# A change to a kernel

A Trainium2 kernel in raw Bass. Each change is traced through the code before it is run; then its result is given, and at the end why.

## The inputs

From the reference program:

~~~python
kernel_name = 'mk_prb_d1_jaxref_r8_953e90'
~~~

The reference program's inputs, by name, type and shape:

~~~text
L0_attn_x: float32 [8, 512, 128]
L0_attn_Wq: float32 [128, 128]
L0_attn_bq: float32 [128]
L0_attn_Wk: float32 [128, 128]
L0_attn_bk: float32 [128]
L0_attn_Wv: float32 [128, 128]
L0_attn_bv: float32 [128]
L0_attn_Wpos: float32 [128, 128]
L0_attn_Wf: float32 [128, 128]
L0_attn_bf: float32 [128]
L0_attn_u: float32 [16, 8]
L0_attn_v: float32 [16, 8]
L0_attn_gamma: float32 [128]
L0_attn_beta: float32 [128]
L0_ffn_W13: float32 [8, 128, 688]
L0_ffn_W2: float32 [8, 344, 128]
L0_ffn_Wr: float32 [128, 8]
~~~

## The kernel

This version passes the check below.

~~~python
from contextlib import ExitStack
import concourse.bass as bass
from concourse import mybir
ALU = mybir.AluOpType
ACT = mybir.ActivationFunctionType
AX = mybir.AxisListType
F32 = mybir.dt.float32
F16 = mybir.dt.float16
ds = bass.ds
P = 128
EPS = 1e-5
TOPK = 2
def build(nc, x, Wq, bq, Wk, bk, Wv, bv, Wpos, Wf, bf, u, v, gamma, beta, W13, W2, Wr, peT, ident, sel, tri, out):
    B, S, D = x.shape
    H, HD = u.shape
    E, F, _ = W2.shape
    T = S // P
    GH = 4
    NG = H // GH
    N = B * NG
    U = GH * T
    FT = -(-F // P)
    FW = [min(P, F - P * f) for f in range(FT)]
    NU = B * E // N
    SCALE = 1.0 / float(D) ** 0.5
    SLOT = P // GH
    assert D == P and S == T * P and SLOT == 4 * HD and NU == 2 and E == 8 and NG == 4
    HIDDEN_AT = {1: (0, 0), 3: (0, 1), 5: (0, 2), 7: (1, 0), 10: (1, 1), 12: (1, 2)}
    DOWN_AT = {0: (1, (0, 1)), 1: (1, (2, 3)), 8: (0, (0, 1)), 9: (0, (2, 3))}
    with ExitStack() as ctx:
        def sb(name, shape, dt=F32):
            return ctx.enter_context(nc.sbuf_tensor(name, shape, dt))
        def sem(name):
            return ctx.enter_context(nc.semaphore(name))
        scratch = nc.dram_tensor("scratch", [GH, S * (S + 1)], F32).ap()
        acc = sb("acc", [P, B, T, D])
        xnT = sb("xnT", [P, 2, B, S], F16)
        quT = sb("quT", [P, 2, B, S], F16)
        qvT = sb("qvT", [P, 2, B, S], F16)
        kT = sb("kT", [P, 2, B, S], F16)
        heads = sb("heads", [P, N, U * HD])
        vv = heads[:, :, :].bitcast(F16).rearrange("p n (c g k d) -> p n c g k d", c=T, g=GH, k=2)
        w13 = sb("w13", [P, 2, E, 2 * F], F16)
        w2 = sb("w2", [P, 2, E, FT, D], F16)
        pall = sb("pall", [P, NG, S], F16)
        idf = sb("idf", [P, P])
        selb = sb("selb", [P, 2, 2, NG, P], F16)
        cw = sb("cw", [P, B * T, E])
        wf_sb = sb("wf_sb", [P, D])
        sums = sb("sums", [P, 2, U])
        rs = sb("rs", [P, U])
        nmax = sb("nmax", [P, U])
        bdr = sb("bdr", [P, GH, T, S])
        bdw = sb("bdw", [P, 2, T, S + 1])
        qus = sb("qus", [P, S], F16)
        qvs = sb("qvs", [P, S], F16)
        ks = sb("ks", [P, S], F16)
        ps = sb("ps", [P, S], F16)
        PTh = sb("PTh", [P, 2, S], F16)
        PTl = sb("PTl", [P, 2, S], F16)
        tmp = sb("tmp", [P, U, HD])
        ob = sb("ob", [P, U * 2 * HD])
        hb = sb("hb", [P, 2, S])
        hh = sb("hh", [P, FT, S], F16)
        hl = sb("hl", [P, FT, S], F16)
        bank = [ctx.enter_context(nc.psum_tensor(f"bank{i}", [P, 512], F32)) for i in range(8)]
        ac_ps, y_ps, bd_ps, tp_ps, x1_ps, x3_ps, misc = bank[0], bank[1], bank[2], bank[3:5], bank[5], bank[6], bank[7]
        bdr_f = bdr[:, :, :, :].rearrange("p a t s -> p (a t s)")
        xn1 = bdr_f[:, 0:2 * S].rearrange("p (r t d) -> p r t d", r=2, t=T)
        xn2 = bdr_f[:, 2 * S:4 * S].rearrange("p (r t d) -> p r t d", r=2, t=T)
        x2T = bdr_f[:, 4 * S:6 * S].rearrange("p (r s) -> p r s", r=2)
        bdw_f = bdw[:, :, :, :].rearrange("p a t s -> p (a t s)")
        wstage = bdw_f[:, 0:2 * 2 * F].rearrange("p (r f) -> p r f", r=2)
        w2stage = bdw_f[:, 4 * F:4 * F + 2 * FT * D].rearrange("p (r f d) -> p r f d", r=2, f=FT)
        Sb_f = bdr_f[:, 6 * S:8 * S]
        wq_sb, wk_sb, wv_sb, wp_sb = (Sb_f[:, i * D:(i + 1) * D] for i in range(4))
        pe_sb = Sb_f[:, 4 * D:4 * D + S]
        Pb_f = bdr_f[:, 8 * S:10 * S]
        rows = Pb_f[0:7, 0:D]
        bv_bc = Pb_f[:, D:2 * D]
        bf_bc = Pb_f[:, 2 * D:3 * D]
        cols = Pb_f[:, 3 * D:3 * D + 8]
        wr_f = Pb_f[:, 3 * D + 8:3 * D + 8 + E]
        mv1 = Pb_f[:, 3 * D + 32:3 * D + 32 + 2 * T].rearrange("p (t k) -> p t k", k=2)
        mv2 = Pb_f[:, 3 * D + 48:3 * D + 48 + 2 * T].rearrange("p (t k) -> p t k", k=2)
        st6 = Pb_f[:, 3 * D + 64:3 * D + 64 + 6 * T].rearrange("p (t k) -> p t k", k=6)
        sd1 = Pb_f[:, 3 * D + 96:3 * D + 96 + T]
        sd2 = Pb_f[:, 3 * D + 104:3 * D + 104 + T]
        rd1 = Pb_f[:, 3 * D + 112:3 * D + 112 + T]
        rd2 = Pb_f[:, 3 * D + 120:3 * D + 120 + T]
        tri_sb = Pb_f[:, 4 * D:4 * D + E * E].rearrange("p (e j) -> p e j", j=E)
        BT = B * T
        lg = Pb_f[:, 5 * D:5 * D + BT * E].rearrange("p (i e) -> p i e", e=E)
        wr_h = qus[:, 0:E]
        wr_l = qus[:, E:2 * E]
        pT_h, pT_l = qvs[:, :], ks[:, :]
        mx = hb[:, 0, 0:BT]
        den = hb[:, 0, 64:64 + BT]
        rden = hb[:, 0, 128:128 + BT]
        rank = hb[:, 1, 0:BT * E].rearrange("p (i e) -> p i e", e=E)
        cmp1 = bdr_f[:, 0:BT * E * E].rearrange("p (i e j) -> p i e j", e=E, j=E)
        cmp2 = bdw_f[:, 0:BT * E * E].rearrange("p (i e j) -> p i e j", e=E, j=E)
        aT = bdr[:, 0, 0:2, :]
        def j_ring(su, f):
            return (FT * su + f) % 2
        def v_part(b, c, k):
            return vv[:, ds(b * NG, NG), c, :, k, :] if not isinstance(b, int) else vv[:, b * NG:(b + 1) * NG, c, :, k, :]
        def v_rows(c):
            return hb[:, 0, c * D:(c + 1) * D].rearrange("p (n g d) -> p n g d", n=NG, g=GH)
        RA = 3
        LT, LL, LV = 2, 3, 4
        names = """v_hi v_lo thi oc ou c_in w_in0 w_in1 x_in w13_hi w13_lo w2_hi w2_lo
            rowsT cols_c cols_s wr_hi wr_lo p_mm p_hi p_lo p_rep p_all mask
            st ag ve sd rd nrm1 st2 ag2 ve2 sd2 rd2 nrm2 accd x1T xhi xlo x2Tm x2Tc qkv qu_hi qv_hi k_hi qu_lo qv_lo k_lo v_c lgm lgc
            route ex selq cwd
            zc qrep krep vrep qus_r ks_r qvs_r ps_r
            ac bd bdev ttr ex_d t te pv rsd oev x13 thd a_d h_d hhi hlo y accs
            met gath fT fTc fy fo""".split()
        s = {n: sem(n) for n in names}
        s_bdw = [sem("bd_written0"), sem("bd_written1")]
        s_bdr = [sem(f"bd_read{g}") for g in range(GH)]
        s_out = sem("out_written")
        s_w = [s["w_in0"], s["w_in1"]]
        NCONST = 17
        block = ctx.enter_context(nc.Block())
        def ge(eng, name, value):
            if isinstance(value, int) and value < 1:
                return
            eng.wait_ge(s[name] if isinstance(name, str) else name, value)
        def met(eng):
            eng.sem_inc(s["met"], 1)
        def hi_lo_terms(n):
            return [(0, 0), (0, 1), (1, 0), (1, 1)][:n]
        @block.sync
        def _(sp):
            sp.dma_start(acc[:, :, :, :].rearrange("p b t d -> p b (t d)"),
                         x.rearrange("b (p t) d -> p b (t d)", t=T)).then_inc(s["x_in"], 16)
            for r, a in enumerate((bq, bk, u, v, gamma, beta)):
                a1 = a.rearrange("h d -> (h d)") if len(a.shape) == 2 else a
                sp.dma_start(rows[r:r + 1, :], a1.rearrange("(a d) -> a d", a=1)).then_inc(s["c_in"], 16)
            sp.dma_start(rows[6:7, :], bq.rearrange("(a d) -> a d", a=1)).then_inc(s["c_in"], 16)
            for dst, a in ((wq_sb, Wq), (wk_sb, Wk), (wv_sb, Wv), (wp_sb, Wpos), (wf_sb[:, :], Wf), (wr_f, Wr),
                           (pe_sb, peT), (idf[:, :], ident), (selb[:, :, :, :, :], sel)):
                sp.dma_start(dst, a).then_inc(s["c_in"], 16)
            sp.dma_start(bv_bc, bv.partition_broadcast(P)).then_inc(s["c_in"], 16)
            sp.dma_start(bf_bc, bf.partition_broadcast(P)).then_inc(s["c_in"], 16)
            sp.dma_start(tri_sb.rearrange("p e j -> p (e j)"), tri.partition_broadcast(P)).then_inc(s["mask"], 16)
            for e in range(E):
                r = e % 2
                ge(sp, "w2_lo", e - 1)
                sp.dma_start(wstage[:, r, :], W13[e]).then_inc(s_w[r], 16)
                sp.dma_start(w2stage[:, r, 0:FT - 1, :],
                             W2[e, 0:(FT - 1) * P, :].rearrange("(f p) d -> p f d", p=P)).then_inc(s_w[r], 16)
                sp.dma_start(w2stage[0:FW[-1], r, FT - 1, :], W2[e, (FT - 1) * P:F, :]).then_inc(s_w[r], 16)
            def write_scores(n, g):
                ge(sp, "bdev", U * n + T * (g + 1))
                met(sp)
                if not isinstance(n, int) or n > 0:
                    ge(sp, s_bdr[g], 16 * n)
                    met(sp)
                sp.dma_start(scratch[g].rearrange("(p w) -> p w", p=P),
                             bdw[:, g % 2, :, :].rearrange("p t s -> p (t s)")).then_inc(s_bdw[g % 2], 16)
            def read_scores(n, g):
                ge(sp, s_bdw[g % 2], 16 * (2 * n + g // 2 + 1))
                met(sp)
                ge(sp, "t", U * (n - 1) + T * (g + 1))
                met(sp)
                sp.dma_start(bdr[:, g, :, :].rearrange("p t s -> p (t s)"),
                             scratch[g, S:S * (S + 1)].rearrange("(p w) -> p w", p=P)).then_inc(s_bdr[g], 16)
            ge(sp, "w2_lo", E)
            for g in range(GH):
                write_scores(0, g)
            ge(sp, "cwd", 1)
            for g in range(RA):
                read_scores(0, g)
            def body(n, last):
                for g in range(GH):
                    if g + RA < GH:
                        read_scores(n, g + RA)
                    elif not last:
                        read_scores(n + 1, g + RA - GH)
                    if not last:
                        write_scores(n + 1, g)
            body(0, False)
            with sp.Fori(1, N - 1) as n:
                body(n, False)
            body(N - 1, True)
            with sp.Fori(0, B) as b:
                sp.wait_ge(s["fo"], b + 1)
                met(sp)
                sp.dma_start(out[ds(b, 1)].rearrange("a (p t) d -> p (a t d)", t=T),
                             acc[:, ds(b, 1), :, :].rearrange("p a t d -> p (a t d)")).then_inc(s_out, 16)
            sp.wait_ge(s_out, 16 * B)
        @block.gpsimd
        def _(pool):
            for e in range(E):
                r = e % 2
                pool.wait_ge(s_w[r], 48 * (e // 2 + 1))
                pool.tensor_copy(w13[:, 0, e, :], wstage[:, r, :]).then_inc(s["w13_hi"], 1)
                pool.tensor_copy(w2[:, 0, e, 0:FT - 1, :], w2stage[:, r, 0:FT - 1, :]).then_inc(s["w2_hi"], 1)
                pool.tensor_copy(w2[0:FW[-1], 0, e, FT - 1, :], w2stage[0:FW[-1], r, FT - 1, :]).then_inc(s["w2_hi"], 1)
                pool.wait_ge(s["w13_hi"], e + 1)
                pool.tensor_tensor(w13[:, 1, e, :], wstage[:, r, :], w13[:, 0, e, :], ALU.subtract).then_inc(s["w13_lo"], 1)
                pool.wait_ge(s["w2_hi"], 2 * e + 2)
                pool.tensor_tensor(w2[:, 1, e, 0:FT - 1, :], w2stage[:, r, 0:FT - 1, :], w2[:, 0, e, 0:FT - 1, :],
                                   ALU.subtract)
                pool.wait_ge(s["w13_lo"], e + 1)
                pool.tensor_tensor(w2[0:FW[-1], 1, e, FT - 1, :], w2stage[0:FW[-1], r, FT - 1, :],
                                   w2[0:FW[-1], 0, e, FT - 1, :], ALU.subtract).then_inc(s["w2_lo"], 1)
            for b in range(B):
                pool.wait_ge(s["nrm1"], b + 1)
                pool.tensor_tensor(acc[:, b, :, :], acc[:, b, :, :],
                                   bf_bc.unsqueeze(1).broadcast_to([P, T, D]), ALU.add).then_inc(s["accd"], 1)
            pool.wait_ge(s["cwd"], 1)
            pool.memset(bdw[:, :, :, 0:1], 0.0).then_inc(s["zc"], 1)
            def split_hidden(n, su, f):
                j = NU * FT * n + FT * su + f
                w = FW[f]
                ge(pool, "h_d", j + 1)
                ge(pool, "y", T * (NU * n + su))
                met(pool)
                pool.tensor_copy(hh[0:w, f, :], hb[0:w, j_ring(su, f), :]).then_inc(s["hhi"], 1)
                ge(pool, "hhi", j + 1)
                pool.tensor_tensor(hl[0:w, f, :], hb[0:w, j_ring(su, f), :], hh[0:w, f, :], ALU.subtract).then_inc(s["hlo"], 1)
            def norm_heads(n):
                ge(pool, "oc", n + 1)
                o = ob[:, :].rearrange("p (i k d) -> p i k d", k=2, d=HD)
                pool.tensor_tensor(tmp[:, :, :], o[:, :, 0, :], o[:, :, 1, :], ALU.add).then_inc(s["ou"], 1)
                ge(pool, "ou", n + 1)
                out_n = heads[:, ds(n, 1), :].rearrange("p a m -> p (a m)").rearrange("p (i d) -> p i d", d=HD)
                pool.tensor_tensor(out_n, tmp[:, :, :], rs[:, :].unsqueeze(2).broadcast_to([P, U, HD]),
                                   ALU.mult).then_inc(s["oev"], 1)
            def body(n, first):
                for i in range(U):
                    if i in HIDDEN_AT:
                        split_hidden(n, *HIDDEN_AT[i])
                    if i == LV and not first:
                        norm_heads(n - 1)
            body(0, True)
            with pool.Fori(1, N) as n:
                body(n, False)
            norm_heads(N - 1)
            def gather_heads(b, r):
                pool.wait_ge(s["oev"], N)
                ge(pool, "fT", b - r)
                met(pool)
                dst = (Pb_f if r else Sb_f)[:, 0:T * D].rearrange("p (t n m) -> p n t m", t=T, n=NG)
                for n in range(NG):
                    src = heads[:, ds(b * NG + n, 1), :].rearrange("p a m -> p (a m)")
                    ins = pool.tensor_copy(dst[:, n].rearrange("p t (g d) -> p t g d", d=HD),
                                           src.rearrange("p (g t d) -> p t g d", g=GH, t=T))
                ins.then_inc(s["gath"], 1)
            gather_heads(0, 0)
            gather_heads(1, 1)
            with pool.Fori(1, B // 2) as i:
                for r in range(2):
                    gather_heads(2 * i + r, r)
        @block.scalar
        def _(act):
            act.wait_ge(s["rowsT"], 1)
            act.activation(cols[:, 0:6], misc[:, 0:6], ACT.Copy).then_inc(s["cols_c"], 1)
            act.wait_ge(s["p_mm"], 1)
            act.activation(pT_h, bank[2][:, :], ACT.Copy).then_inc(s["p_hi"], 1)
            for g in range(NG):
                act.wait_ge(s["p_rep"], g + 1)
                act.activation(pall[:, g, :], bank[3 + g % 2][:, :], ACT.Copy).then_inc(s["p_all"], 1)
            act.wait_ge(s["cols_s"], 2)
            def batch(b, r):
                act.wait_ge(s["ve"], b + 1)
                act.activation(sd1, sd1, ACT.Sqrt).then_inc(s["sd"], 1)
                act.wait_ge(s["ve2"], b + 1)
                act.activation(sd2, sd2, ACT.Sqrt).then_inc(s["sd2"], 1)
                act.wait_ge(s["x1T"], b + 1)
                act.activation(xnT[:, 0, ds(b, 1), :].rearrange("p a s -> p (a s)"), bank[0][:, :],
                               ACT.Copy).then_inc(s["xhi"], 1)
                act.wait_ge(s["x2Tm"], b + 1)
                act.activation(x2T[:, r, :].rearrange("p (q t) -> p q t", t=T),
                               bank[1][:, :].rearrange("p (t q) -> p q t", t=T),
                               ACT.Identity, bias=cols[:, 5:6], scale=cols[:, 4:5]).then_inc(s["x2Tc"], 1)
                act.wait_ge(s["qkv"], 3 * b + 1)
                act.activation(quT[:, 0, ds(b, 1), :].rearrange("p a s -> p (a s)"), bank[3][:, :], ACT.Identity,
                               bias=cols[:, 6:7]).then_inc(s["qu_hi"], 1)
                act.activation(qvT[:, 0, ds(b, 1), :].rearrange("p a s -> p (a s)"), bank[3][:, :], ACT.Identity,
                               bias=cols[:, 7:8]).then_inc(s["qv_hi"], 1)
                act.wait_ge(s["qkv"], 3 * b + 2)
                act.activation(kT[:, 0, ds(b, 1), :].rearrange("p a s -> p (a s)"), bank[4][:, :], ACT.Identity,
                               bias=cols[:, 1:2]).then_inc(s["k_hi"], 1)
                for c in range(T):
                    act.wait_ge(s["v_c"], b + 1)
                    ins = act.activation(v_part(b, c, 0), v_rows(c), ACT.Copy)
                ins.then_inc(s["v_hi"], 1)
            batch(0, 0)
            batch(1, 1)
            with act.Fori(1, B // 2) as i:
                for r in range(2):
                    batch(2 * i + r, r)
            act.wait_ge(s["route"], 1)
            act.activation(lg, lg, ACT.Exp).then_inc(s["ex"], 1)
            def evac_qv(n):
                ge(act, "qrep", n + 1)
                act.activation(qvs[:, :].rearrange("p (t q) -> p t q", t=T),
                               bd_ps[:, :].rearrange("p (q t) -> p t q", t=T), ACT.Copy).then_inc(s["qvs_r"], 1)
            def evac_k(n):
                ge(act, "krep", n + 1)
                act.activation(ks[:, :], x3_ps[:, :], ACT.Copy).then_inc(s["ks_r"], 1)
            def evac_scores(n, i):
                g, t = divmod(i, T)
                if t == 0:
                    ge(act, s_bdw[g % 2], 16 * (2 * n + g // 2))
                ge(act, "bd", U * n + i + 1)
                act.activation(bdw[:, g % 2, t, 1:S + 1], bd_ps[:, :], ACT.Copy).then_inc(s["bdev"], 1)
            def softmax_exp(n, i):
                k = U * n + i
                ge(act, "ttr", k + 1)
                e = bdr[:, i // T, i % T, :]
                act.activation(e, e, ACT.Exp, bias=nmax[:, i:i + 1], scale=-1.0,
                               accum_out=sums[:, ds(n % 2, 1), i:i + 1].rearrange("p a b -> p (a b)")).then_inc(s["ex_d"], 1)
            def evac_hi(n, i):
                k = U * n + i
                ge(act, "t", k + 1)
                ge(act, "pv", k - 1)
                act.activation(PTh[:, i % 2, :], tp_ps[i % 2][:, :], ACT.Copy).then_inc(s["thi"], 1)
            def gate(n, su, f):
                j = NU * FT * n + FT * su + f
                w = FW[f]
                ge(act, "x13", j + 1)
                ge(act, "hlo", j - 1)
                act.activation(hb[0:w, j_ring(su, f), :], x1_ps[0:w, :], ACT.Tanh, scale=0.5).then_inc(s["thd"], 1)
            def body(n, first, last, ahead=True):
                for i in range(U):
                    if not last:
                        evac_scores(n + 1, i)
                    if i == U - 1 and not last:
                        evac_k(n + 1)
                        if ahead:
                            evac_qv(n + 2)
                    if i - 1 in HIDDEN_AT:
                        gate(n, *HIDDEN_AT[i - 1])
                    softmax_exp(n, i)
                    if i >= LT:
                        evac_hi(n, i - LT)
                    elif not first:
                        evac_hi(n - 1, U + i - LT)
            act.wait_ge(s["zc"], 1)
            evac_qv(0)
            for i in range(U):
                evac_scores(0, i)
            evac_k(0)
            evac_qv(1)
            body(0, True, False)
            with act.Fori(1, N - 2) as n:
                body(n, False, False)
            body(N - 2, False, False, ahead=False)
            body(N - 1, False, True)
            for i in range(U - LT, U):
                evac_hi(N - 1, i)
            def evac_heads(b, r):
                ge(act, "fT", b + 1)
                ge(act, "fy", b - r)
                act.activation(aT[:, r, :], bank[0][:, :], ACT.Copy).then_inc(s["fTc"], 1)
            evac_heads(0, 0)
            evac_heads(1, 1)
            with act.Fori(1, B // 2) as i:
                for r in range(2):
                    evac_heads(2 * i + r, r)
        @block.tensor
        def _(pe):
            pe.wait_ge(s["c_in"], 16 * 18)
            pe.transpose(misc[:, 0:7], rows, idf[0:7, 0:7]).then_inc(s["rowsT"], 1)
            pe.matmul(bank[2][:, :], wp_sb, pe_sb, start=True, stop=True).then_inc(s["p_mm"], 1)
            pe.wait_ge(s["p_hi"], 1)
            pe.wait_ge(s["p_lo"], 1)
            for g in range(NG):
                ge(pe, "p_all", g - 1)
                for part, src in enumerate((pT_h, pT_l)):
                    mm = pe.matmul(bank[3 + g % 2][:, :], selb[:, 1, part, g, :], src, start=(part == 0), stop=(part == 1))
                mm.then_inc(s["p_rep"], 1)
            pe.wait_ge(s["p_all"], NG)
            pe.wait_ge(s["wr_lo"], 1)
            def batch(b, r):
                pe.wait_ge(s["nrm1"], b + 1)
                ge(pe, "xlo", b)
                for t in range(T):
                    mm = pe.transpose(bank[0][:, t * P:(t + 1) * P], xn1[:, r, t, :],
                                      idf[:, :])
                mm.then_inc(s["x1T"], 1)
                pe.wait_ge(s["nrm2"], b + 1)
                ge(pe, "x2Tc", b)
                for t in range(T):
                    mm = pe.transpose(bank[1][:, t * P:(t + 1) * P], xn2[:, r, t, :],
                                      idf[:, :])
                mm.then_inc(s["x2Tm"], 1)
                pe.wait_ge(s["x2Tc"], b + 1)
                xt = x2T[:, r, :]
                ge(pe, "qv_lo", b)
                pe.matmul(bank[3][:, :], wq_sb, xt, start=True, stop=True).then_inc(s["qkv"], 1)
                ge(pe, "k_lo", b)
                pe.matmul(bank[4][:, :], wk_sb, xt, start=True, stop=True).then_inc(s["qkv"], 1)
                ge(pe, "v_c", b)
                for c in range(T):
                    mm = pe.matmul(bank[5][:, c * D:(c + 1) * D],
                                   x2T[:, r, c * P:(c + 1) * P], wv_sb, start=True, stop=True)
                mm.then_inc(s["qkv"], 1)
                pe.wait_ge(s["xlo"], b + 1)
                terms = hi_lo_terms(4)
                for t in range(T):
                    for m, (a, w) in enumerate(terms):
                        mm = pe.matmul(misc[:, ds((b * T + t) * E, E)],
                                       xnT[:, a, ds(b, 1), t * P:(t + 1) * P].rearrange("p a s -> p (a s)"),
                                       wr_l if w else wr_h, start=(m == 0), stop=(m == 3))
                mm.then_inc(s["lgm"], 1)
            batch(0, 0)
            batch(1, 1)
            with pe.Fori(1, B // 2) as i:
                for r in range(2):
                    batch(2 * i + r, r)
            pe.wait_ge(s["lgc"], 1)
            pe.wait_ge(s["v_lo"], B)
            pe.wait_ge(s["k_lo"], B)
            pe.wait_ge(s["qv_lo"], B)
            pe.wait_ge(s["w2_lo"], E)
            def replicate(dst, src, pattern, n):
                for part in range(2):
                    mm = pe.matmul(dst[:, :], selb[:, pattern, part, ds(n % NG, 1), :].rearrange("p a m -> p (a m)"),
                                   src[:, part, ds(n // NG, 1), :].rearrange("p a s -> p (a s)"),
                                   start=(part == 0), stop=(part == 1))
                return mm
            def rep_qv(n):
                if not isinstance(n, int) or n > 0:
                    ge(pe, "bdev", U * n)
                replicate(bd_ps, qvT, 0, n).then_inc(s["qrep"], 1)
            def rep_qu_k(n):
                if not isinstance(n, int) or n > 0:
                    ge(pe, "h_d", NU * FT * n)
                replicate(x1_ps, quT, 0, n).then_inc(s["vrep"], 1)
                replicate(x3_ps, kT, 1, n).then_inc(s["krep"], 1)
            def position_scores(n, i):
                g, t = divmod(i, T)
                if i == 0:
                    ge(pe, "qvs_r", n + 1)
                    ge(pe, "ps_r", n + 1)
                ge(pe, "bdev", U * n + i)
                r = slice(SLOT * g, SLOT * (g + 1))
                pe.matmul(bd_ps[:, :], qvs[r, t * P:(t + 1) * P], ps[r, :], start=True, stop=True).then_inc(s["bd"], 1)
            def content_scores(n, i):
                g, t = divmod(i, T)
                if i == 0:
                    ge(pe, "qus_r", n + 1)
                    ge(pe, "ks_r", n + 1)
                ge(pe, "ttr", U * n + i)
                r = slice(SLOT * g, SLOT * (g + 1))
                pe.matmul(ac_ps[:, :], qus[r, t * P:(t + 1) * P], ks[r, :], start=True, stop=True).then_inc(s["ac"], 1)
            def transposes(n, i):
                k = U * n + i
                ge(pe, "ex_d", k + 1)
                ge(pe, "te", k - 1)
                for c in range(T):
                    mm = pe.transpose(tp_ps[i % 2][:, c * P:(c + 1) * P], bdr[:, i // T, i % T, c * P:(c + 1) * P], idf[:, :])
                mm.then_inc(s["t"], 1)
            def weighted_v(n, i):
                g, t = divmod(i, T)
                k = U * n + i
                ge(pe, "te", k + 1)
                if i == 0:
                    ge(pe, "oc", n)
                steps = [(c, pt) for c in range(T) for pt in (PTh, PTl)]
                for m, (c, pt) in enumerate(steps):
                    mm = pe.matmul(misc[:, i * 2 * HD:(i + 1) * 2 * HD], pt[:, i % 2, c * P:(c + 1) * P],
                                   vv[:, ds(n, 1), c, g, :, :].rearrange("p a k d -> p (a k d)"),
                                   start=(m == 0), stop=(m == len(steps) - 1))
                mm.then_inc(s["pv"], 1)
            def hidden(n, su, f):
                j = NU * FT * n + FT * su + f
                w = FW[f]
                ge(pe, "h_d", j)
                e, b = n // NG, NU * (n % NG) + su
                for dst, o in ((x1_ps, 0), (x3_ps, F)):
                    for m, (wp, xp) in enumerate(hi_lo_terms(3)):
                        mm = pe.matmul(dst[0:w, :],
                                       w13[:, wp, ds(e, 1), o + P * f:o + P * f + w].rearrange("p a m -> p (a m)"),
                                       xnT[:, xp, ds(b, 1), :].rearrange("p a s -> p (a s)"),
                                       start=(m == 0), stop=(m == 2))
                mm.then_inc(s["x13"], 1)
            def down(n, su, t):
                y = T * (NU * n + su) + t
                e = n // NG
                if t == 0:
                    ge(pe, "hlo", FT * (NU * n + su) + FT)
                    ge(pe, "accs", T * (NU * n + su))
                o = t * D
                steps = [(f, hp, wp) for f in range(FT) for hp, wp in hi_lo_terms(3)]
                for m, (f, hp, wp) in enumerate(steps):
                    w = FW[f]
                    h = (hl if hp else hh)[0:w, f, t * P:(t + 1) * P]
                    mm = pe.matmul(y_ps[:, o:o + D], h, w2[0:w, wp, ds(e, 1), f, :].rearrange("p a d -> p (a d)"),
                                   start=(m == 0), stop=(m == len(steps) - 1))
                mm.then_inc(s["y"], 1)
            def body(n, first, last, ahead=True):
                for i in range(U):
                    content_scores(n, i)
                    if not last:
                        position_scores(n + 1, i)
                    if i == U - 1 and not last:
                        rep_qu_k(n + 1)
                        if ahead:
                            rep_qv(n + 2)
                    if i >= LV:
                        weighted_v(n, i - LV)
                    elif not first:
                        weighted_v(n - 1, U + i - LV)
                    if i >= LT:
                        transposes(n, i - LT)
                    elif not first:
                        transposes(n - 1, U + i - LT)
                    if i in HIDDEN_AT:
                        hidden(n, *HIDDEN_AT[i])
                    su, tiles = DOWN_AT.get(i, (0, ()))
                    for t in tiles:
                        if not (su and first):
                            down(n - su, su, t)
            rep_qv(0)
            for i in range(U):
                position_scores(0, i)
            rep_qu_k(0)
            rep_qv(1)
            body(0, True, False)
            with pe.Fori(1, N - 2) as n:
                body(n, False, False)
            body(N - 2, False, False, ahead=False)
            body(N - 1, False, True)
            for i in range(U, U + LV):
                weighted_v(N - 1, i - LV)
                if i - LT < U:
                    transposes(N - 1, i - LT)
            for t in range(T):
                down(N - 1, 1, t)
            pe.wait_ge(s["oev"], N)
            pe.wait_ge(s["accs"], N * NU * T)
            def project(b, r):
                pe.wait_ge(s["gath"], b + 1)
                ge(pe, "fTc", b)
                for t in range(T):
                    mm = pe.transpose(bank[0][:, t * P:(t + 1) * P], Sb_f[:, t * D:(t + 1) * D] if r == 0 else
                                      Pb_f[:, t * D:(t + 1) * D], idf[:, :])
                mm.then_inc(s["fT"], 1)
                pe.wait_ge(s["fTc"], b + 1)
                ge(pe, "fo", b)
                for t in range(T):
                    mm = pe.matmul(bank[2][:, t * D:(t + 1) * D], aT[:, r, t * P:(t + 1) * P], wf_sb[:, :],
                                   start=True, stop=True)
                mm.then_inc(s["fy"], 1)
            project(0, 0)
            project(1, 1)
            with pe.Fori(1, B // 2) as i:
                for r in range(2):
                    project(2 * i + r, r)
        @block.vector
        def _(dve):
            V = nc.vector
            dve.wait_ge(s["cols_c"], 1)
            V.tensor_tensor(cols[:, 6:7], cols[:, 0:1], cols[:, 2:3], ALU.add).then_inc(s["cols_s"], 1)
            V.tensor_tensor(cols[:, 7:8], cols[:, 0:1], cols[:, 3:4], ALU.add).then_inc(s["cols_s"], 1)
            V.tensor_copy(wr_h, wr_f).then_inc(s["wr_hi"], 1)
            dve.wait_ge(s["wr_hi"], 1)
            V.tensor_tensor(wr_l, wr_f, wr_h, ALU.subtract).then_inc(s["wr_lo"], 1)
            dve.wait_ge(s["p_hi"], 1)
            V.tensor_tensor(pT_l, bank[2][:, :], pT_h, ALU.subtract).then_inc(s["p_lo"], 1)
            dve.wait_ge(s["cols_s"], 2)
            dve.wait_ge(s["x_in"], 16)
            def norm_rows(b, src, dst, mv, sd, rd, s_st, s_ag, s_ve, s_sd, s_rd, s_nrm):
                ge(dve, s_ag, T * b)
                for t in range(T):
                    V.bn_stats(st6[:, t, :], src(t)).then_inc(s[s_st], 1)
                for t in range(T):
                    dve.wait_ge(s[s_st], T * b + t + 1)
                    met(dve)
                    V.bn_aggr(mv[:, t, :], st6[:, t, :]).then_inc(s[s_ag], 1)
                dve.wait_ge(s[s_ag], T * (b + 1))
                V.tensor_scalar(sd, mv[:, :, 1], EPS, None, ALU.add).then_inc(s[s_ve], 1)
                dve.wait_ge(s[s_sd], b + 1)
                V.reciprocal(rd, sd).then_inc(s[s_rd], 1)
                dve.wait_ge(s[s_rd], b + 1)
                for t in range(T):
                    ins = V.tensor_scalar(dst(t), src(t), mv[:, t, 0:1], rd[:, t:t + 1], ALU.subtract, ALU.mult)
                ins.then_inc(s[s_nrm], 1)
            def batch(b, ring):
                def tile_of(a, r):
                    return lambda t: a[:, r, t, :] if isinstance(r, int) else \
                        a[:, ds(r, 1), t, :].rearrange("p a d -> p (a d)")
                norm_rows(b, tile_of(acc, b), tile_of(xn1, ring), mv1, sd1, rd1, "st", "ag", "ve", "sd", "rd", "nrm1")
                dve.wait_ge(s["nrm1"], b + 1)
                norm_rows(b, tile_of(xn1, ring), tile_of(xn2, ring), mv2, sd2, rd2, "st2", "ag2", "ve2", "sd2", "rd2",
                          "nrm2")
                def low(name, dst, src, hi, bias, after, count):
                    dve.wait_ge(s[after], count)
                    one = lambda a: a[:, ds(b, 1), :].rearrange("p a s -> p (a s)")
                    if bias is None:
                        V.tensor_tensor(one(dst), src, one(hi), ALU.subtract).then_inc(s[name], 1)
                    else:
                        V.scalar_tensor_tensor(out=one(dst), in0=src, scalar=bias, in1=one(hi), op0=ALU.add,
                                               op1=ALU.subtract).then_inc(s[name], 1)
                low("xlo", xnT[:, 1], bank[0][:, :], xnT[:, 0], None, "xhi", b + 1)
                low("qu_lo", quT[:, 1], bank[3][:, :], quT[:, 0], cols[:, 6:7], "qv_hi", b + 1)
                low("qv_lo", qvT[:, 1], bank[3][:, :], qvT[:, 0], cols[:, 7:8], "qv_hi", b + 1)
                low("k_lo", kT[:, 1], bank[4][:, :], kT[:, 0], cols[:, 1:2], "k_hi", b + 1)
                dve.wait_ge(s["qkv"], 3 * b + 3)
                ge(dve, "v_lo", b)
                V.tensor_tensor(hb[:, 0, :].rearrange("p (c d) -> p c d", c=T),
                                bank[5][:, :].rearrange("p (c d) -> p c d", c=T),
                                bv_bc.unsqueeze(1).broadcast_to([P, T, D]), ALU.add).then_inc(s["v_c"], 1)
                dve.wait_ge(s["v_hi"], b + 1)
                for c in range(T):
                    ins = V.tensor_tensor(v_part(b, c, 1), v_rows(c), v_part(b, c, 0), ALU.subtract)
                ins.then_inc(s["v_lo"], 1)
            batch(0, 0)
            batch(1, 1)
            with dve.Fori(1, B // 2) as i:
                for r in range(2):
                    batch(2 * i + r, r)
            chain = [0]
            def step(ins):
                ins.then_inc(s["selq"], 1)
                chain[0] += 1
                dve.wait_ge(s["selq"], chain[0])
            dve.wait_ge(s["lgm"], B)
            dve.wait_ge(s["mask"], 16)
            V.tensor_copy(lg, misc[:, 0:BT * E].rearrange("p (i e) -> p i e", e=E)).then_inc(s["lgc"], 1)
            dve.wait_ge(s["lgc"], 1)
            step(V.tensor_reduce(mx, lg, AX.X, ALU.max))
            V.tensor_tensor(lg, lg, mx.unsqueeze(2).broadcast_to([P, BT, E]), ALU.subtract).then_inc(s["route"], 1)
            dve.wait_ge(s["ex"], 1)
            dve.wait_ge(s["w2_lo"], E)
            pj = lg.unsqueeze(2).broadcast_to([P, BT, E, E])
            pi = lg.unsqueeze(3).broadcast_to([P, BT, E, E])
            step(V.tensor_tensor(cmp1, pj, pi, ALU.is_gt))
            step(V.tensor_tensor(cmp2, pj, pi, ALU.is_equal))
            step(V.tensor_tensor(cmp2, cmp2, tri_sb.unsqueeze(1).broadcast_to([P, BT, E, E]), ALU.mult))
            step(V.tensor_tensor(cmp1, cmp1, cmp2, ALU.add))
            step(V.tensor_reduce(rank, cmp1, AX.X, ALU.add))
            step(V.tensor_scalar(rank, rank, float(TOPK), 0.5, ALU.is_lt, ALU.mult))
            step(V.tensor_tensor(rank, rank, lg, ALU.mult))
            step(V.tensor_reduce(den, rank, AX.X, ALU.add))
            step(V.tensor_scalar(den, den, 2.0, None, ALU.mult))
            step(V.reciprocal(rden, den))
            V.tensor_tensor(cw[:, :, :], rank, rden.unsqueeze(2).broadcast_to([P, BT, E]), ALU.mult).then_inc(s["cwd"], 1)
            dve.wait_ge(s["accd"], B)
            dve.wait_ge(s["cwd"], 1)
            def evac_qu(n):
                ge(dve, "vrep", n + 1)
                V.tensor_copy(qus[:, :].rearrange("p (t q) -> p t q", t=T),
                              x1_ps[:, :].rearrange("p (q t) -> p t q", t=T)).then_inc(s["qus_r"], 1)
            def add_scores(n, i):
                g, t = divmod(i, T)
                k = U * n + i
                ge(dve, "ac", k + 1)
                if t == 0:
                    ge(dve, s_bdr[g], 16 * (n + 1))
                ge(dve, "ex_d", k - U + 1) if not isinstance(n, int) or n > 0 else None
                met(dve)
                V.tensor_tensor_reduce(out=bdr[:, g, t, :], in0=ac_ps[:, :], in1=bdr[:, g, t, :],
                                       scale=-SCALE, scalar=3.0e38, op0=ALU.add, op1=ALU.min,
                                       accum_out=nmax[:, i:i + 1]).then_inc(s["ttr"], 1)
            def evac_T(n, i):
                k = U * n + i
                ge(dve, "thi", k + 1)
                ge(dve, "pv", k - 1)
                V.tensor_tensor(PTl[:, i % 2, :], tp_ps[i % 2][:, :], PTh[:, i % 2, :], ALU.subtract).then_inc(s["te"], 1)
            def evac_out(n):
                ge(dve, "pv", U * (n + 1))
                ge(dve, "oev", n)
                V.tensor_copy(ob[:, :], misc[:, 0:U * 2 * HD])
                V.reciprocal(rs[:, :], sums[:, ds(n % 2, 1), :].rearrange("p a i -> p (a i)")).then_inc(s["oc"], 1)
            def copy_p(n):
                ge(dve, "p_all", NG)
                if not isinstance(n, int) or n > 0:
                    ge(dve, "bd", U * n)
                V.tensor_copy(ps[:, :], pall[:, ds(n % NG, 1), :].rearrange("p a s -> p (a s)")).then_inc(s["ps_r"], 1)
            def hidden(n, su, f):
                j = NU * FT * n + FT * su + f
                w = FW[f]
                ge(dve, "thd", j + 1)
                h = hb[0:w, j_ring(su, f), :]
                V.scalar_tensor_tensor(out=h, in0=h, scalar=1.0, in1=x1_ps[0:w, :], op0=ALU.add,
                                       op1=ALU.mult).then_inc(s["a_d"], 1)
                ge(dve, "a_d", j + 1)
                V.tensor_tensor(h, h, x3_ps[0:w, :], ALU.mult).then_inc(s["h_d"], 1)
            def add_expert(n, su, t):
                y = T * (NU * n + su) + t
                e, b = n // NG, NU * (n % NG) + su
                ge(dve, "y", T * (NU * n + su + 1))
                ge(dve, "accs", T * (NU * n + su))
                a = acc[:, ds(b, 1), t, :].rearrange("p a d -> p (a d)")
                V.scalar_tensor_tensor(out=a, in0=y_ps[:, t * D:(t + 1) * D],
                                       scalar=cw[:, ds(b * T + t, 1), ds(e, 1)].rearrange("p a e -> p (a e)"),
                                       in1=a, op0=ALU.mult, op1=ALU.add).then_inc(s["accs"], 1)
            def add_experts(n, i, first):
                su, tiles = DOWN_AT.get(i, (0, ()))
                if T - 1 in tiles and not (su and first):
                    for t in range(T):
                        add_expert(n - su, su, t)
            def body(n, first, last, ahead=True):
                for i in range(U + 1):
                    if i < U:
                        if i == LV and not first:
                            evac_out(n - 1)
                        add_scores(n, i)
                        if i == U - 1 and not last:
                            evac_qu(n + 1)
                            if ahead:
                                copy_p(n + 2)
                        if i >= LL:
                            evac_T(n, i - LL)
                        elif not first:
                            evac_T(n - 1, U + i - LL)
                    if i - 1 in HIDDEN_AT:
                        hidden(n, *HIDDEN_AT[i - 1])
                    add_experts(n, i - 1, first)
            copy_p(0)
            evac_qu(0)
            copy_p(1)
            body(0, True, False)
            with dve.Fori(1, N - 2) as n:
                body(n, False, False)
            body(N - 2, False, False, ahead=False)
            body(N - 1, False, True)
            for i in range(U - LL, U):
                evac_T(N - 1, i)
            evac_out(N - 1)
            for t in range(T):
                add_expert(N - 1, 1, t)
            with dve.Fori(0, B) as b:
                dve.wait_ge(s["fy"], b + 1)
                a = acc[:, ds(b, 1), :, :].rearrange("p a t d -> p (a t d)")
                V.tensor_tensor(a, a, bank[2][:, :], ALU.add).then_inc(s["fo"], 1)
_INS = ['L0_attn_x', 'L0_attn_Wq', 'L0_attn_bq', 'L0_attn_Wk', 'L0_attn_bk', 'L0_attn_Wv', 'L0_attn_bv',
        'L0_attn_Wpos', 'L0_attn_Wf', 'L0_attn_bf', 'L0_attn_u', 'L0_attn_v', 'L0_attn_gamma', 'L0_attn_beta',
        'L0_ffn_W13', 'L0_ffn_W2', 'L0_ffn_Wr']
def shape_constants(S, D, H, HD, E):
    import numpy as np
    pos = np.arange(S, dtype=np.float32)
    inv_freq = (np.float32(1.0) / np.power(np.float32(10000.0), np.arange(0.0, D, 2.0, dtype=np.float32) / np.float32(D)))
    angles = pos[:, None] * inv_freq[None, :].astype(np.float32)
    pe = np.zeros((S, D), np.float32)
    pe[:, 0::2] = np.sin(angles)
    pe[:, 1::2] = np.cos(angles)
    sel = np.zeros((H, HD, 2, 2, H // 4, 4, 4, HD), np.float16)
    for h in range(H):
        for d in range(HD):
            for pattern, parts in enumerate(((0, 0, 1, 1), (0, 1, 0, 1))):
                for copy, part in enumerate(parts):
                    sel[h, d, pattern, part, h // 4, h % 4, copy, d] = 1.0
    tri = np.tril(np.ones((E, E), np.float32), -1)
    return {
        "peT": np.ascontiguousarray(pe.T), "ident": np.eye(128, dtype=np.float32),
        "sel": sel.reshape(H * HD, 2, 2, H // 4, 128), "tri": tri.reshape(-1),
    }
def kernel(**inputs):
    import numpy as _np
    import concourse.bacc as _bacc
    from concourse import mybir as _mybir
    from concourse.bass_utils import run_bass_kernel_spmd as _run
    nc = _bacc.Bacc("TRN2", target_bir_lowering=False, num_devices=1)
    arrays, args = {}, []
    given = {n: _np.ascontiguousarray(inputs[n]) for n in _INS}
    B, S, D = given['L0_attn_x'].shape
    H, HD = given['L0_attn_u'].shape
    E = given['L0_ffn_Wr'].shape[1]
    given.update(shape_constants(S, D, H, HD, E))
    for name, a in given.items():
        arrays[f"in_{name}_dram"] = a
        args.append(nc.dram_tensor(f"in_{name}_dram", a.shape, _mybir.dt.from_np(a.dtype), kind="ExternalInput").ap())
    args.append(nc.dram_tensor("out_0_dram", (B, S, D), F32, kind="ExternalOutput").ap())
    build(nc, *args)
    r = _run(nc, [arrays], core_ids=[0])
    return r.results[0]["out_0_dram"]
~~~

## The check

Each version is built for the chip and then run in the instruction-level simulator with its race detector on. The run must end, and the outputs must be finite and agree with the reference within bounds. A version can fail by a data race, a semaphore race, a deadlock, NaN or inf, wrong values, a read of memory that it has not written, or a refusal by the build. The simulator fills memory that was never written with NaN and refuses most reads of bytes that still belong to an earlier tile.

## Change 1, to the kernel above

~~~diff
--- before.py
+++ after.py
@@ -25,8 +25,9 @@
     SCALE = 1.0 / float(D) ** 0.5
     SLOT = P // GH
     assert D == P and S == T * P and SLOT == 4 * HD and NU == 2 and E == 8 and NG == 4
-    HIDDEN_AT = {1: (0, 0), 3: (0, 1), 5: (0, 2), 7: (1, 0), 10: (1, 1), 12: (1, 2)}
-    DOWN_AT = {0: (1, (0, 1)), 1: (1, (2, 3)), 8: (0, (0, 1)), 9: (0, (2, 3))}
+    GATE_AT = {0: (0, 0), 4: (0, 1), 6: (0, 2), 8: (1, 0), 12: (1, 1), 14: (1, 2)}
+    LINEAR_AT = {i + 1: st for i, st in GATE_AT.items()}
+    DOWN_AT = {2: (1, (0, 1)), 3: (1, (2, 3)), 10: (0, (0, 1)), 11: (0, (2, 3))}
     with ExitStack() as ctx:
         def sb(name, shape, dt=F32):
             return ctx.enter_context(nc.sbuf_tensor(name, shape, dt))
@@ -114,7 +115,7 @@
             st ag ve sd rd nrm1 st2 ag2 ve2 sd2 rd2 nrm2 accd x1T xhi xlo x2Tm x2Tc qkv qu_hi qv_hi k_hi qu_lo qv_lo k_lo v_c lgm lgc
             route ex selq cwd
             zc qrep krep vrep qus_r ks_r qvs_r ps_r
-            ac bd bdev ttr ex_d t te pv rsd oev x13 thd a_d h_d hhi hlo y accs
+            ac bd bdev ttr ex_d t te pv rsd oev x1d x3d thd a_d h_d hhi hlo y accs
             met gath fT fTc fy fo""".split()
         s = {n: sem(n) for n in names}
         s_bdw = [sem("bd_written0"), sem("bd_written1")]
@@ -232,8 +233,8 @@
                                    ALU.mult).then_inc(s["oev"], 1)
             def body(n, first):
                 for i in range(U):
-                    if i in HIDDEN_AT:
-                        split_hidden(n, *HIDDEN_AT[i])
+                    if i in GATE_AT:
+                        split_hidden(n, *GATE_AT[i])
                     if i == LV and not first:
                         norm_heads(n - 1)
             body(0, True)
@@ -302,7 +303,7 @@
                                bd_ps[:, :].rearrange("p (q t) -> p t q", t=T), ACT.Copy).then_inc(s["qvs_r"], 1)
             def evac_k(n):
                 ge(act, "krep", n + 1)
-                act.activation(ks[:, :], x3_ps[:, :], ACT.Copy).then_inc(s["ks_r"], 1)
+                act.activation(ks[:, :], tp_ps[0][:, :], ACT.Copy).then_inc(s["ks_r"], 1)
             def evac_scores(n, i):
                 g, t = divmod(i, T)
                 if t == 0:
@@ -323,7 +324,7 @@
             def gate(n, su, f):
                 j = NU * FT * n + FT * su + f
                 w = FW[f]
-                ge(act, "x13", j + 1)
+                ge(act, "x1d", j + 1)
                 ge(act, "hlo", j - 1)
                 act.activation(hb[0:w, j_ring(su, f), :], x1_ps[0:w, :], ACT.Tanh, scale=0.5).then_inc(s["thd"], 1)
             def body(n, first, last, ahead=True):
@@ -334,8 +335,8 @@
                         evac_k(n + 1)
                         if ahead:
                             evac_qv(n + 2)
-                    if i - 1 in HIDDEN_AT:
-                        gate(n, *HIDDEN_AT[i - 1])
+                    if i - 1 in GATE_AT:
+                        gate(n, *GATE_AT[i - 1])
                     softmax_exp(n, i)
                     if i >= LT:
                         evac_hi(n, i - LT)
@@ -429,11 +430,14 @@
                 if not isinstance(n, int) or n > 0:
                     ge(pe, "bdev", U * n)
                 replicate(bd_ps, qvT, 0, n).then_inc(s["qrep"], 1)
-            def rep_qu_k(n):
+            def rep_qu(n):
                 if not isinstance(n, int) or n > 0:
-                    ge(pe, "h_d", NU * FT * n)
-                replicate(x1_ps, quT, 0, n).then_inc(s["vrep"], 1)
-                replicate(x3_ps, kT, 1, n).then_inc(s["krep"], 1)
+                    ge(pe, "accs", T * (NU * n - 1))
+                replicate(y_ps, quT, 0, n).then_inc(s["vrep"], 1)
+            def rep_k(n):
+                if not isinstance(n, int) or n > 0:
+                    ge(pe, "te", U * n - LT - LV + LL)
+                replicate(tp_ps[0], kT, 1, n).then_inc(s["krep"], 1)
             def position_scores(n, i):
                 g, t = divmod(i, T)
                 if i == 0:
@@ -454,6 +458,8 @@
                 k = U * n + i
                 ge(pe, "ex_d", k + 1)
                 ge(pe, "te", k - 1)
+                if i == U - LT:
+                    ge(pe, "ks_r", n + 2) if not isinstance(n, int) or n < N - 1 else None
                 for c in range(T):
                     mm = pe.transpose(tp_ps[i % 2][:, c * P:(c + 1) * P], bdr[:, i // T, i % T, c * P:(c + 1) * P], idf[:, :])
                 mm.then_inc(s["t"], 1)
@@ -469,24 +475,25 @@
                                    vv[:, ds(n, 1), c, g, :, :].rearrange("p a k d -> p (a k d)"),
                                    start=(m == 0), stop=(m == len(steps) - 1))
                 mm.then_inc(s["pv"], 1)
-            def hidden(n, su, f):
+            def hidden(n, su, f, linear):
                 j = NU * FT * n + FT * su + f
                 w = FW[f]
-                ge(pe, "h_d", j)
+                dst, o, free, done = (x3_ps, F, "h_d", "x3d") if linear else (x1_ps, 0, "a_d", "x1d")
+                ge(pe, free, j)
                 e, b = n // NG, NU * (n % NG) + su
-                for dst, o in ((x1_ps, 0), (x3_ps, F)):
-                    for m, (wp, xp) in enumerate(hi_lo_terms(3)):
-                        mm = pe.matmul(dst[0:w, :],
-                                       w13[:, wp, ds(e, 1), o + P * f:o + P * f + w].rearrange("p a m -> p (a m)"),
-                                       xnT[:, xp, ds(b, 1), :].rearrange("p a s -> p (a s)"),
-                                       start=(m == 0), stop=(m == 2))
-                mm.then_inc(s["x13"], 1)
+                for m, (wp, xp) in enumerate(hi_lo_terms(3)):
+                    mm = pe.matmul(dst[0:w, :],
+                                   w13[:, wp, ds(e, 1), o + P * f:o + P * f + w].rearrange("p a m -> p (a m)"),
+                                   xnT[:, xp, ds(b, 1), :].rearrange("p a s -> p (a s)"),
+                                   start=(m == 0), stop=(m == 2))
+                mm.then_inc(s[done], 1)
             def down(n, su, t):
                 y = T * (NU * n + su) + t
                 e = n // NG
                 if t == 0:
                     ge(pe, "hlo", FT * (NU * n + su) + FT)
                     ge(pe, "accs", T * (NU * n + su))
+                    ge(pe, "qus_r", n + su + 1)
                 o = t * D
                 steps = [(f, hp, wp) for f in range(FT) for hp, wp in hi_lo_terms(3)]
                 for m, (f, hp, wp) in enumerate(steps):
@@ -501,9 +508,10 @@
                     if not last:
                         position_scores(n + 1, i)
                     if i == U - 1 and not last:
-                        rep_qu_k(n + 1)
+                        rep_qu(n + 1)
                         if ahead:
                             rep_qv(n + 2)
+                        rep_k(n + 1)
                     if i >= LV:
                         weighted_v(n, i - LV)
                     elif not first:
@@ -512,8 +520,10 @@
                         transposes(n, i - LT)
                     elif not first:
                         transposes(n - 1, U + i - LT)
-                    if i in HIDDEN_AT:
-                        hidden(n, *HIDDEN_AT[i])
+                    if i in GATE_AT:
+                        hidden(n, *GATE_AT[i], linear=False)
+                    if i in LINEAR_AT:
+                        hidden(n, *LINEAR_AT[i], linear=True)
                     su, tiles = DOWN_AT.get(i, (0, ()))
                     for t in tiles:
                         if not (su and first):
@@ -521,7 +531,8 @@
             rep_qv(0)
             for i in range(U):
                 position_scores(0, i)
-            rep_qu_k(0)
+            rep_qu(0)
+            rep_k(0)
             rep_qv(1)
             body(0, True, False)
             with pe.Fori(1, N - 2) as n:
@@ -648,7 +659,7 @@
             def evac_qu(n):
                 ge(dve, "vrep", n + 1)
                 V.tensor_copy(qus[:, :].rearrange("p (t q) -> p t q", t=T),
-                              x1_ps[:, :].rearrange("p (q t) -> p t q", t=T)).then_inc(s["qus_r"], 1)
+                              y_ps[:, :].rearrange("p (q t) -> p t q", t=T)).then_inc(s["qus_r"], 1)
             def add_scores(n, i):
                 g, t = divmod(i, T)
                 k = U * n + i
@@ -675,14 +686,19 @@
                 if not isinstance(n, int) or n > 0:
                     ge(dve, "bd", U * n)
                 V.tensor_copy(ps[:, :], pall[:, ds(n % NG, 1), :].rearrange("p a s -> p (a s)")).then_inc(s["ps_r"], 1)
-            def hidden(n, su, f):
+            def silu2(n, su, f):
                 j = NU * FT * n + FT * su + f
                 w = FW[f]
                 ge(dve, "thd", j + 1)
                 h = hb[0:w, j_ring(su, f), :]
                 V.scalar_tensor_tensor(out=h, in0=h, scalar=1.0, in1=x1_ps[0:w, :], op0=ALU.add,
                                        op1=ALU.mult).then_inc(s["a_d"], 1)
+            def times_linear(n, su, f):
+                j = NU * FT * n + FT * su + f
+                w = FW[f]
+                ge(dve, "x3d", j + 1)
                 ge(dve, "a_d", j + 1)
+                h = hb[0:w, j_ring(su, f), :]
                 V.tensor_tensor(h, h, x3_ps[0:w, :], ALU.mult).then_inc(s["h_d"], 1)
             def add_expert(n, su, t):
                 y = T * (NU * n + su) + t
@@ -699,7 +715,7 @@
                     for t in range(T):
                         add_expert(n - su, su, t)
             def body(n, first, last, ahead=True):
-                for i in range(U + 1):
+                for i in range(U):
                     if i < U:
                         if i == LV and not first:
                             evac_out(n - 1)
@@ -712,8 +728,12 @@
                             evac_T(n, i - LL)
                         elif not first:
                             evac_T(n - 1, U + i - LL)
-                    if i - 1 in HIDDEN_AT:
-                        hidden(n, *HIDDEN_AT[i - 1])
+                    if i - 1 in GATE_AT:
+                        silu2(n, *GATE_AT[i - 1])
+                    if i - 1 in LINEAR_AT:
+                        times_linear(n, *LINEAR_AT[i - 1])
+                    if i == 0 and not first:
+                        times_linear(n - 1, *LINEAR_AT[U - 1])
                     add_experts(n, i - 1, first)
             copy_p(0)
             evac_qu(0)
@@ -725,6 +745,7 @@
             body(N - 1, False, True)
             for i in range(U - LL, U):
                 evac_T(N - 1, i)
+            times_linear(N - 1, *LINEAR_AT[U - 1])
             evac_out(N - 1)
             for t in range(T):
                 add_expert(N - 1, 1, t)
~~~

### Trace

1. The hunks, in order.
 - Tables: HIDDEN_AT becomes GATE_AT {0,4,6,8,12,14} and LINEAR_AT {1,5,7,9,13,15}. DOWN_AT moves to 2, 3 (su=1) and 10, 11 (su=0).
 - Semaphores: `x13` becomes `x1d` and `x3d`.
 - Pool: `split_hidden` follows GATE_AT.
 - ACT: `evac_k` reads tp_ps[0] (bank3) instead of x3_ps. `gate` waits `x1d` and follows GATE_AT.
 - PE: `rep_qu` now writes y_ps (bank1) and waits `accs`. `rep_k` writes tp_ps[0] and waits `te`. `transposes` waits `ks_r` at i=14. `hidden` does one half per call. `down` gains a `qus_r` wait. The prologue is reordered.
 - DVE: `evac_qu` reads y_ps. `hidden` splits into `silu2` and `times_linear`. The loop is `range(U)`, the last linear runs in the next body at i=0, and one more runs in the tail.

2. Sizes. The asserts give T=4, S=512, HD=8, GH=4, U=16, NG=4, E=8. NU = B*8/(4B) = 2. `e = n // NG` must run to 8 experts, so N=32 and B=8. HIDDEN_AT's three f values give FT=3. No buffer grows.

3. x1_ps (bank5). PE gate j waits `ge(pe, free, j)` on `a_d`. `a_d` is incremented by `silu2` after it reads x1_ps, and `silu2` itself waits `thd` j+1, so ACT's read is over too. For j=1: PE at i=4 needs a_d≥1, which DVE issues at i=1. For j=2: PE at i=6 needs a_d 2, from DVE i=5 after `thd` 2 from ACT i=5, which needs x1d 2 from PE i=4. This closes without a cycle.

4. x3_ps (bank6). PE linear j waits `h_d` ≥ j, the reader's own count. `times_linear` waits `x3d` j+1 and `a_d` j+1, so both the matmul and the in-place h are complete. For j=5 of n the matmul is at PE i=15. The product is at DVE i=0 of n+1, or in the tail for N-1. The order of j on DVE stays 0..5.

5. hb and hh. `gate` waits hlo≥j-1, so ring slot j%2 is free of split j-2. Is gate j=6n+1 (ACT i=5) stuck behind split 6n-1? That split needs h_d 6n from DVE i=0 of body n. That DVE step needs `add_scores(n,0)` and `evac_T(n-1,13)`, since U+0-LL = 13. It is available from PE and ACT work of the previous body. `split_hidden` also waits y≥4(2n+su). Split(n,0,0) therefore follows down(n-1,1) at PE i=2,3, and gate at ACT i=7 needs it only later. No cycle appears.

6. bank3 as k staging. `rep_k(n)` is issued in body n-1 at i=15, before transposes(n-1,13). The last even tile then written is 12, issued at i=14. Its final reader is `evac_T`, whose count is 16(n-1)+13 = 16n-3. The wait is `U * n - LT - LV + LL` = 16n-2-4+3 = 16n-3, an exact match. The next even tile is 14, in body n at i=0. It waits `ks_r` n+1 in this numbering (transposes(n-1,14) waits n-1+2). `evac_k(n)` supplies exactly that count. For n=N-1 the guard `n < N - 1` drops the wait, which is right, since `evac_k` runs only N=32 times.

7. Does rep_k at i=15 deadlock with DVE? DVE i=15 runs add_scores, evac_qu, copy_p, then evac_T(12). evac_qu needs `vrep`, issued before rep_k. copy_p needs bd 16(n+1) in rep_k's n, from position_scores issued earlier at the same i. evac_T needs thi 12 from ACT i=14 and pv from weighted_v(10) at PE i=14. rep_qv needs bdev from ACT i=15, which precedes `evac_k` there. All of these can proceed.

8. bank1 as qu staging. `rep_qu(n)` waits accs≥4(2n-1), meaning add_expert(n-1,0) is complete. Down(n-1,0) was at PE i=10,11 and its adds come at DVE i=12, before i=15. So the partial result is read before it is overwritten. In the prologue, bank1's earlier reader was ACT's x2T evacuation, and PE waited `x2Tc` inside each batch.

9. The new wait in `down`: `ge(pe, "qus_r", n + su + 1)`. Its purpose is that down(n,1), run in body n+1, must not overwrite y_ps before evac_qu(n+1). evac_qu(m) brings `qus_r` to m+1.
 - First use: down(0,0) in body 0 at i=10 waits 1, from evac_qu(0).
 - Middle: down(9,1) in body 10 waits 11, from evac_qu(10) issued by DVE in body 9 at i=15.
 - Last su=1 call in the loop structure: down(30,1) in body 31 waits 32, from evac_qu(31) in body N-2.
 - Tail: `for t in range(T): down(N - 1, 1, t)` has n=31 and su=1, so at t=0 it waits 31+1+1 = 33.

10. Is there a 33rd increment of `qus_r`? The only increment is in `evac_qu`. Its calls are `evac_qu(0)` before body 0 and `evac_qu(n + 1)` under `i == U - 1 and not last`. That covers bodies 0, 1..29 and 30, giving evac_qu(1) to evac_qu(31). The total is 1+31 = 32 = N. Body N-1 has `last=True` and issues none. `ge` skips only an int value below 1, and 33 passes through to `wait_ge`. Unlike the `ks_r` wait, no `n < N - 1` guard stands here. For any N the demand is N+1 against a supply of N.

11. What follows. PE stops in its tail before the last four down tiles. `y` stays at 4·63 = 252, so DVE's tail `add_expert(N - 1, 1, t)`, which waits y≥256, never starts. `accs` and `fy` do not arrive, `fo` stays 0, and SP waits on `fo` for ever. No engine clears or adds to `qus_r`.

12. Remaining places. `times_linear(N - 1, ...)` in the tail has its x3d from PE i=15 of the last body. Every new DVE operand is one PSUM tensor and one SBUF tensor. The Trainium skill's PSUM page allows at most one tensor input from PSUM for a VectorE instruction, and that holds. No unordered bank reuse was found.

13. Forecast. The bank hand-overs are all ordered by the reader's count, so no race is expected before the end. The unmet wait of 33 on a semaphore that reaches 32 is certain on every schedule. The run is expected to hang in PE's tail.

Verdict before the run: it deadlocks (chance of passing: 3 in 100).

### Result

The version deadlocked.

~~~text
DeadlockException: Deadlock detected!
simulate(): machine quiescent with 42 timeline(s) still parked — deadlock:
  core 0 I-1566: parked on SemWait { wait: SyncWait { sync_type: semaphore, id: 185, ant_name: Some("fT"), wait_mode: sem_ge_imm, wait_value: Some(1), wait_reg: None }, receive_overhead_ns: 8 }
  core 0 I-269: parked on SemWait { wait: SyncWait { sync_type: semaphore, id: 188, ant_name: Some("fo"), wait_mode: sem_ge_reg, wait_value: None, wait_reg: Some("SP_tmp_266") }, receive_overhead_ns: 0 }
  core 0 I-4145: parked on SemWait { wait: SyncWait { sync_type: semaphore, id: 160, ant_name: Some("qus_r"), wait_mode: sem_ge_imm, wait_value: Some(33), wait_reg: None }, receive_overhead_ns: 29 }
[cut]
~~~

## Trying a fix

Steps 9 to 11 found this fault. I-4145 is parked on `qus_r` for 33, the tail's wait in `down`; `fT` 1 and `fo` are consequences. The message is cut thereafter. The wait needs step 6's kind of guard, since the last `down` follows no further staging.

~~~diff
--- before.py
+++ after.py
@@ -494,5 +494,5 @@
                     ge(pe, "hlo", FT * (NU * n + su) + FT)
                     ge(pe, "accs", T * (NU * n + su))
-                    ge(pe, "qus_r", n + su + 1)
+                    ge(pe, "qus_r", n + su + 1) if not isinstance(n, int) or n + su < N else None
                 o = t * D
                 steps = [(f, hp, wp) for f in range(FT) for hp, wp in hi_lo_terms(3)]
~~~

The guard drops only the wait for 33. The highest remaining demand is 32, which `evac_qu(31)` supplies, and `down(30, 1)` and `down(31, 0)` already wait for it, so no staging read of `y_ps` is left unordered. The tail's `hlo` wait is met by `times_linear`, after which `y`, `accs`, `fT` and `fo` can follow. The risk is a race or wrong value that the deadlock hid, but the recounted bank hand-overs hold. Chance of passing: 92 in 100.

The patched version passed the check.

The run confirms that the guarded wait lets the tail finish and that no race or wrong value lay behind the deadlock; the patched version was not run on a chip. The patch cures the fault and gives up no overlap and no part of the change: calls in the loop keep their wait, and `qus_r` at 32 already covers the tail. No other place needs mending, since the `ks_r` wait in `transposes` carries its own guard. One link of the try is shortened: the increments of `hlo` come from `split_hidden` on Pool, which waits for the `h_d` that `times_linear` brings.

## Why change 1 failed

The rule comes from the code: a wait for at least a count can pass only if the increments that the program issues add up to that count. No `rep_qu(N)` is issued, so the tail has no further staged copy in `y_ps` to guard, and no `evac_qu(N)` brings a 33rd increment.

Before the change, the staging for `qus` used `x1_ps`, `down` had no such wait, and the `qus_r` wait in `content_scores` stood inside the bodies, where it asks for at most N.

A chip would hang as well (not run): the count is fixed by the program, and the Trainium skill's hang-debugging page names unsatisfiable semaphore waits as a likely cause.

The trace in hindsight. The trace's forecast was right, by the right cause. Steps 9 and 10 decided it.

One detail is loosely worded. Step 11 says "`accs` and `fy` do not arrive". `accs` does rise, to 252 of the 256 that PE's later wait needs; only `fy` stays at 0. The consequence drawn, that `fo` stays 0, stands.

Four smaller statements are inexact. Step 1 says that the prologue is reordered, but there `rep_qu(0)`, `rep_k(0)` and `rep_qv(1)` keep the order that `rep_qu_k(0)` and `rep_qv(1)` had; the order changes in the body, where `rep_k` now follows `rep_qv`. Step 2 says that the asserts give T=4 and S=512, but they only state `S == T * P`; the values follow from the 512-column banks, which are written and read whole against S columns. Step 5 credits the previous body alone, but `add_scores(n, 0)` also needs `content_scores(n, 0)`, which PE issues at i=0 of body n; no cycle follows from that. Step 12 gives every new DVE instruction a PSUM and an SBUF operand, but the copy in `evac_qu` reads only `y_ps`; the limit of one PSUM input still holds.

The counts te 16n-3, `ks_r` n+1 and accs 8n-4 hold on recount. The `rep_k`, `rep_qu` and ring hand-overs in steps 3 to 8 are supported by the patched version, which keeps those lines, alters only this wait and passes.

To carry over. When a wait is added to a helper that is also called in an epilogue, substitute the epilogue's arguments and compare the value with the total increments issued, especially where the producer is skipped in the last iteration.
